# Graph aggregation layer followed by a top-two mixture-of-experts feed-forward layer

A Trainium2 kernel in raw Bass, and a series of changes to it. Each change is traced through the code, then its result is given.

The first phase walks the tokens in tiles of 128 rows, four tiles to a group: the scalar engine normalises rows, the tensor engine aggregates neighbours and applies the GNN weights, and the vector engine adds the result into `X`, takes the second set of statistics and routes each token. The sync engine transposes the normalised rows for scoring, and the Pool engine scatters them into per-expert lists in DRAM. The second phase walks blocks of 256 list rows through `hidden`, `gelus`, `cut`, `output` and `results`, with two buffers per stage, and scatters the results into `parts`. A last loop adds the two gated parts into `X` and stores it. Order between engines comes from counted semaphores, as does much of the order within one, and the steady part of each phase is a hardware loop with unrolled ends.

## The inputs

The reference program's inputs, by name, type and shape:

~~~text
x: float32 [128, 64, 256]
adj: int32 [64, 64]
L0_gnn_W: float32 [256, 512]
L0_gnn_b: float32 [256]
L0_ffn_Wg: float32 [256, 8]
L0_ffn_bg: float32 [8]
L0_ffn_W1: float32 [8, 256, 384]
L0_ffn_b1: float32 [8, 384]
L0_ffn_W2: float32 [8, 384, 256]
L0_ffn_b2: float32 [8, 256]
~~~

## The kernel

This version passes the check below. Parts that the changes do not touch are left out, as marked.

~~~python
def build(nc, x, adj, adj_t, gnn_wt, gnn_b, wg, bg, w1, b1_t, w2, b2, consts_f, consts_h, out):
    from contextlib import ExitStack
    import concourse.bass as bass
    from concourse import mybir
    F32, F16, BF16 = mybir.dt.float32, mybir.dt.float16, mybir.dt.bfloat16
    I32, U32 = mybir.dt.int32, mybir.dt.uint32
    ALU = mybir.AluOpType
    ACT = mybir.ActivationFunctionType
    AX_X = mybir.AxisListType.X
    ds = bass.ds
    P = 128
    B, NODES, D = x.shape
    TOKENS = B * NODES
    TILES = TOKENS // P
    EXPERTS, _, H = w1.shape
    GROUP = 4
    GROUPS = TILES // GROUP
    DC, HC = D // P, H // P
    EPS = 1e-5
    X_SCALE = 256.0
    W_SCALE = 1024.0
    H_SCALE = 64.0
    BLOCK = 256
    HALVES = BLOCK // P
    LIST_ROWS = TOKENS + BLOCK
    BLOCKS = 2 * TOKENS // BLOCK + EXPERTS
    ZERO_LIST = EXPERTS * LIST_ROWS
    ROWS = ZERO_LIST + BLOCK
    ROW32 = D + EXPERTS
    ROW16 = 2 * ROW32
    NOWHERE = 1 << 20
    RING = 4 * GROUP
    WCOLS = DC * H
    WRING = 4
# ... lines 35 to 41 left out
    NCF = col
    lists = nc.dram_tensor("lists", [ROWS, ROW32], I32).ap()
    lists16 = lists.bitcast(F16)
    parts = nc.dram_tensor("parts", [2 * TOKENS, D], F32).ap()
    with ExitStack() as ctx:
        def sb(name, shape, dt):
            return ctx.enter_context(nc.sbuf_tensor(name, shape, dt))
        def sem(name):
            return ctx.enter_context(nc.semaphore(name))
        bank = [ctx.enter_context(nc.psum_tensor(f"bank{i}", [P, 512], F32)) for i in range(8)]
# ... lines 52 to 57 left out
        X = sb("X", [P, TILES * D], F32)
        cf = sb("cf", [P, NCF], F32)
        ch = sb("ch", [P, 2 * P], F16)
        def const(name):
            a, n = cols[name]
            return cf[:, a:a + n]
# ... lines 64 to 120 left out
        skip = sb("skip", [P, EXPERTS], F32)
        passed = sb("passed", [P, BLOCKS * EXPERTS], F32)
        skipped = sb("skipped", [P, BLOCKS * EXPERTS], F32)
        owner_f = sb("owner_f", [P, BLOCKS], F32)
        start_f = sb("start_f", [P, 2 * BLOCKS], F32)
        owner = sb("owner", [P, BLOCKS], I32)
        weights_at = sb("weights_at", [P, BLOCKS], I32)
        start = sb("start", [P, BLOCKS], I32)
        list_end = sb("list_end", [P, EXPERTS], I32)
        zeros = sb("zeros", [P, HALVES * ROW32], I32)
        xT = sb("xT", [P, 2 * 2 * DC * BLOCK], F16)
        dest = sb("dest", [P, 2 * HALVES], I32)
        HCOLS = 2 * HC * BLOCK
# ... lines 134 to 137 left out
        CR = 4
# ... lines 139 to 210 left out
        N_CONST = 11
        def in_loop(s):
            return not isinstance(s, int)
        def has(s, g):
            return in_loop(s) or 0 <= g < GROUPS
        def has_tile(s, t):
            return in_loop(s) or 0 <= t < TILES
        def wait(eng, semaphore, value):
            if not isinstance(value, int) or value > 0:
                eng.wait_ge(semaphore, value)
        def apart(eng, s):
            if in_loop(s):
                eng.sem_inc(s_apart, 1)
        def ring(g):
            return (g % (RING // GROUP)) * GROUP
        block = ctx.enter_context(nc.Block())
        @block.sync
        def _(sp):
            sp.dma_start(X3[:, 0:GROUP, :], x_dram[:, 0:GROUP, :]).then_inc(s_x, 16)
# ... lines 230 to 236 left out
                sp.dma_start(X3[:, g * GROUP:(g + 1) * GROUP, :],
                             x_dram[:, g * GROUP:(g + 1) * GROUP, :]).then_inc(s_x, 16)
            def transposes(g):
                for j in range(GROUP):
                    t = g * GROUP + j
                    sp.wait_ge(s_lo2, t + 1)
                    apart(sp, g)
                    wait(sp, s_sp, t - GROUP + 1)
                    apart(sp, g)
                    sp.dma_start_transpose(
                        gT[:, j * 2 * D:(j + 1) * 2 * D].rearrange("p (c t) -> p c t", t=P),
                        row16[:, ds((ring(g) + j) * ROW16, 2 * D)]).then_inc(s_gT[j], 16)
            def load_and_transpose(g):
                sp.wait_ge(s_x, (g + 4) * 16)
                sp.dma_start(X3[:, ds((g + 4) * GROUP, GROUP), :],
                             x_dram[:, ds((g + 4) * GROUP, GROUP), :]).then_inc(s_x, 16)
                transposes(g)
# ... lines 254 to 263 left out
                             zeros[:, :]).then_inc(s_pad, 16)
            sp.dma_start(lists[ZERO_LIST:ROWS, :].rearrange("(p h) c -> p (h c)", h=HALVES),
                         zeros[:, :]).then_inc(s_pad, 16)
            sp.wait_ge(s_pad, 16 * (EXPERTS + 1))
            sp.wait_ge(s_listed, 1)
            sp.wait_ge(s_tables, 2)
            def load_rows(b, k):
                r = sp.value_load(start[0:1, ds(b, 1)], min_val=0, max_val=ROWS - BLOCK)
                wait(sp, s_hp, HC * (b - 1))
                sp.dma_start_transpose(
                    xT[:, k * 2 * DC * BLOCK:(k + 1) * 2 * DC * BLOCK]
                    .rearrange("p (c t) -> p c t", t=BLOCK),
                    lists16[ds(r, BLOCK), 0:2 * D]).then_inc(s_xT[k], 16)
            def load_dest(b, k, n):
                r = sp.value_load(start[0:1, ds(b, 1)], min_val=0, max_val=ROWS - BLOCK)
                e = sp.value_load(owner[0:1, ds(b, 1)], min_val=0, max_val=EXPERTS - 1)
                wait(sp, s_part[k], 16 * HALVES * n)
                sp.dma_start(dest[:, k * HALVES:(k + 1) * HALVES],
                             lists[ds(r, BLOCK), ds(e + D, 1)].rearrange("(h p) c -> p (h c)", p=P),
                             allow_slow_non_contiguous=True).then_inc(s_dest[k], 16)
            load_rows(0, 0)
            load_rows(1, 1)
            load_rows(2, 0)
            load_dest(0, 0, 0)
            load_rows(3, 1)
            load_dest(1, 1, 0)
            with sp.Fori(2, BLOCKS // 2) as n:
                load_rows(2 * n, 0)
                load_dest(2 * n - 2, 0, n - 1)
                load_rows(2 * n + 1, 1)
                load_dest(2 * n - 1, 1, n - 1)
            load_dest(BLOCKS - 2, 0, BLOCKS // 2 - 1)
            load_dest(BLOCKS - 1, 1, BLOCKS // 2 - 1)
            for k in range(2):
                sp.wait_ge(s_part[k], 16 * HALVES * (BLOCKS // 2))
            ranks = parts.rearrange("(r t p) d -> p r t d", p=P, r=2)
            def part_load(g, k):
                wait(sp, s_sum, (g - CR + 1) * GROUP)
                a = k * 2 * GROUP * D
                for r in range(2):
                    sp.dma_start(pt[:, a + r * GROUP * D:a + (r + 1) * GROUP * D]
                                 .rearrange("p (t d) -> p t d", d=D),
                                 ranks[:, r, ds(g * GROUP, GROUP), :]).then_inc(s_pt[k], 16)
# ... lines 307 to 312 left out
        def _(pool):
# ... lines 314 to 319 left out
            def w_load(k):
                e, which = k % EXPERTS, k // EXPERTS
                src = (w1_dram, w2_dram)[which][:, e]
                a = (k % WRING) * WCOLS
                pool.dma_start(w_in[:, a:a + WCOLS].rearrange("p (c h) -> p c h", h=src.shape[2]),
                               src).then_inc(s_w[k % WRING], 16)
            for k in range(WRING):
                w_load(k)
            pool.wait_ge(s_const, 16 * N_CONST)
            m = const("mask")
            nc.gpsimd.tensor_copy(bpart[:, 0:D], bb[:, :]).then_inc(s_bias, 1)
# ... lines 331 to 365 left out
            def scatters(g, k):
                pool.wait_ge(s_place, g + 1)
                apart(pool, g)
                for j in range(GROUP):
                    slot = k * GROUP + j
                    for r in range(2):
                        pool.indirect_dma_start(
                            out=lists,
                            out_offset=bass.IndirectOffsetOnAxis(
                                ap=place[:, 2 * slot + r:2 * slot + r + 1], axis=0),
                            in_=row[:, slot * ROW32:(slot + 1) * ROW32], in_offset=None,
                        ).then_inc(s_scat[k], 16)
            NR = RING // GROUP
            PER = 16 * 2 * GROUP
            def scattered(n, k):
                pool.wait_ge(s_scat[k], PER * (n + 1))
                pool.sem_inc(s_free, 1)
# ... lines 383 to 386 left out
            with pool.Fori(1, GROUPS // NR) as n:
                scatters(n * NR, 0)
                scattered(n - 1, NR - 1)
                for k in range(1, NR):
                    scatters(n * NR + k, k)
                    scattered(n, k - 1)
            pool.wait_ge(s_scat[NR - 1], PER * (GROUPS // NR))
            pool.sem_inc(s_listed, 1)
            def part_scatter(b, k, n):
                pool.wait_ge(s_dest[k], 16 * (n + 1))
                pool.wait_ge(s_y, b + 1)
                apart(pool, b)
                for h in range(HALVES):
                    i = k * HALVES + h
                    pool.indirect_dma_start(
                        out=parts,
                        out_offset=bass.IndirectOffsetOnAxis(ap=dest[:, i:i + 1], axis=0),
                        in_=y[:, i * D:(i + 1) * D], in_offset=None,
                        bounds_check=2 * TOKENS - 1, oob_is_err=False,
                    ).then_inc(s_part[k], 16)
# ... lines 407 to 410 left out
        def _(act):
            act.dma_start(cf[:, :], consts_f).then_inc(s_const, 16)
            act.dma_start(ch[:, :], consts_h).then_inc(s_const, 16)
            act.dma_start(gw[:, :].rearrange("p (c o) -> p c o", o=D),
                          gnn_wt.rearrange("(c p) o -> p c o", p=P)).then_inc(s_const, 16)
            act.dma_start(bb[:, :], gnn_b.partition_broadcast(P)).then_inc(s_const, 16)
            act.dma_start(wg_f[:, :].rearrange("p (c e) -> p c e", e=EXPERTS),
                          wg.rearrange("(c p) e -> p c e", p=P)).then_inc(s_const, 16)
            act.dma_start(b1s[:, :], b1_t).then_inc(s_const, 16)
            act.dma_start(b2s[:, :], b2.rearrange("x e -> (x e)").partition_broadcast(P)).then_inc(s_const, 16)
            for j in range(GROUP - 1):
                act.dma_start(bg4[:, j * EXPERTS:(j + 1) * EXPERTS], bg.partition_broadcast(P)).then_inc(s_const, 16)
            act.dma_start(bg4[:, (GROUP - 1) * EXPERTS:], bg.partition_broadcast(P)).then_inc(s_const, 16)
            act.wait_ge(s_const, 16 * N_CONST)
            def step(s, j):
                tau = GROUP * s + j
                if j == 3 and has(s, s + 1):
                    g = s + 1
                    act.wait_ge(s_mv1, GROUP * (g + 1))
                    nc.scalar.activation(sd1[:, :], mv1[:, 1:2 * GROUP:2], ACT.Sqrt,
                                         bias=const("eps"), scale=1.0 / X_SCALE ** 2).then_inc(s_sd1, 1)
                if j == 2 and has(s, s - 1):
                    g = s - 1
                    act.wait_ge(s_mv2, GROUP * (g + 1))
                    nc.scalar.activation(sd2[:, :], mv2[:, 1:2 * GROUP:2], ACT.Sqrt,
                                         bias=const("eps"), scale=1.0 / X_SCALE ** 2).then_inc(s_sd2, 1)
                if has_tile(s, tau):
                    k = j % 2
                    src = X[:, ds(tau * D, D)]
                    act.wait_ge(s_nm1, s + 1)
                    wait(act, s_lo1, tau - 1)
                    wait(act, s_nbp, tau - 1)
                    nc.scalar.activation(xf1[:, k * D:(k + 1) * D], src, ACT.Identity,
                                         bias=nm1[:, ds(tau, 1)], scale=rs1[:, ds(tau, 1)])
                    nc.scalar.activation(xn1[:, k * 2 * D:k * 2 * D + D], src, ACT.Identity,
                                         bias=nm1[:, ds(tau, 1)], scale=rs1[:, ds(tau, 1)]).then_inc(s_hi1, 1)
                if has_tile(s, tau - 1):
                    k = (j + 1) % 2
                    act.wait_ge(s_nbp, tau)
                    wait(act, s_gnn, tau - 2)
                    nc.scalar.activation(z[:, k * 2 * D:(k + 1) * 2 * D], ps_nb[k][:, :], ACT.Copy,
                                         scale=1.0 / X_SCALE).then_inc(s_z, 1)
                if has_tile(s, tau - 7):
                    t = tau - 7
                    g, jj = (s - 2, j + 1) if j < 3 else (s - 1, 0)
                    k = (j + 1) % 2
                    src = X[:, ds(t * D, D)]
                    act.wait_ge(s_nm2, g + 1)
                    wait(act, s_lo2, t - 1)
                    wait(act, s_free, g - RING // GROUP + 1)
                    nc.scalar.activation(xf2[:, k * D:(k + 1) * D], src, ACT.Identity,
                                         bias=nm2[:, ds(t, 1)], scale=rs2[:, ds(t, 1)])
                    nc.scalar.activation(row16[:, ds((ring(g) + jj) * ROW16, D)], src, ACT.Identity,
                                         bias=nm2[:, ds(t, 1)], scale=rs2[:, ds(t, 1)]).then_inc(s_hi2, 1)
            for s in range(-1, 6):
                for j in range(GROUP):
                    step(s, j)
            with act.Fori(6, GROUPS - 1) as s:
                for j in range(GROUP):
                    step(s, j)
            for s in range(GROUPS - 1, GROUPS + 2):
                for j in range(GROUP):
                    step(s, j)
            def gelus(b, k):
                e = act.value_load(owner[0:1, ds(b, 1)], min_val=0, max_val=EXPERTS - 1)
                for c in range(HC):
                    act.wait_ge(s_hp, HC * b + c + 1)
                    wait(act, s_hl, HC * (b - 2) + c + 1)
                    a = (k * HC + c) * BLOCK
                    nc.scalar.activation(hf[:, a:a + BLOCK], ps_h[k][c][:, 0:BLOCK], ACT.Gelu,
                                         bias=b1s[:, ds(e * HC + c, 1)],
                                         scale=1.0 / (X_SCALE * W_SCALE)).then_inc(s_gelu, 1)
# ... lines 483 to 489 left out
            with act.Fori(0, GROUPS) as g:
                act.wait_ge(s_sum, GROUP * (g + 1))
                act.dma_start(out_dram[:, ds(g * GROUP, GROUP), :],
                              X3[:, ds(g * GROUP, GROUP), :]).then_inc(s_out, 16)
            act.wait_ge(s_out, 16 * GROUPS)
        @block.tensor
        def _(pe):
            mm = nc.tensor.matmul
            pe.wait_ge(s_const, 16 * N_CONST)
            pe.wait_ge(s_nb, 1)
            mm(ps_place[:, 0:P], ones, nb[:, 0:P], start=True, stop=True).then_inc(s_degp, 1)
            pe.wait_ge(s_deg, 1)
            pe.wait_ge(s_nb, 2)
            pe.wait_ge(s_bias, 9)
            pe.wait_ge(s_wgr, 1)
            def step(s, j):
                tau = GROUP * s + j
                if has_tile(s, tau):
                    k = j % 2
                    pe.wait_ge(s_lo1, tau + 1)
                    wait(pe, s_z, tau - 1)
                    for c in range(DC):
                        for part in range(2):
                            a = k * 2 * D + part * D + c * P
                            last = mm(ps_nb[k][:, c * 2 * P:(c + 1) * 2 * P], xn1[:, a:a + P], nb[:, :],
                                      start=part == 0, stop=part == 1)
                    last.then_inc(s_nbp, 1)
                if has_tile(s, tau - 1):
                    k = (j + 1) % 2
                    o = ps_gnn[k][:, 0:D]
                    pe.wait_ge(s_z, tau)
                    wait(pe, s_x1, tau - 2)
                    mm(o, deg_rows[:, :], bias_rows[:, :], start=True, stop=False)
                    for c in range(DC):
                        a = k * 2 * D + c * 2 * P
                        mm(o, z[:, a:a + P], gw[:, (DC + c) * D:(DC + c + 1) * D], start=False, stop=False)
                        last = mm(o, z[:, a + P:a + 2 * P], gw[:, c * D:(c + 1) * D],
                                  start=False, stop=c == DC - 1)
                    last.then_inc(s_gnn, 1)
                if j == 0 and has(s, s - 4):
                    g = s - 4
                    pe.wait_ge(s_chose, g + 1)
                    n = EXPERTS
                    mm(ps_place[:, 0:GROUP * n], below, chose[:, :], start=True, stop=False)
                    for i in range(GROUP):
                        mm(ps_place[:, i * n:(i + 1) * n], ones, before[:, :], start=False, stop=False)
                        for q in range(i):
                            last = mm(ps_place[:, i * n:(i + 1) * n], ones, chose[:, q * n:(q + 1) * n],
                                      start=False, stop=(i, q) == (GROUP - 1, GROUP - 2))
                    last.then_inc(s_pp, 1)
                if has_tile(s, tau - 11):
                    t = tau - 11
                    g, jj = (s - 3, j + 1) if j < 3 else (s - 2, 0)
                    pe.wait_ge(s_gT[jj], 16 * (g + 1))
                    wait(pe, s_score, g)
                    o = ps_score[:, jj * EXPERTS:(jj + 1) * EXPERTS]
                    for c in range(DC):
                        hi = gT[:, jj * 2 * D + c * P:jj * 2 * D + (c + 1) * P]
                        lo = gT[:, jj * 2 * D + D + c * P:jj * 2 * D + D + (c + 1) * P]
                        wh = wg_h[:, c * EXPERTS:(c + 1) * EXPERTS]
                        wl = wg_h[:, (DC + c) * EXPERTS:(DC + c + 1) * EXPERTS]
                        mm(o, hi, wl, start=c == 0, stop=False)
                        mm(o, lo, wh, start=False, stop=False)
                        last = mm(o, hi, wh, start=False, stop=c == DC - 1)
                    last.then_inc(s_sp, 1)
            for s in range(0, 4):
                for j in range(GROUP):
# ... lines 557 to 560 left out
            for s in range(GROUPS, GROUPS + 4):
                for j in range(GROUP):
                    step(s, j)
            pe.wait_ge(s_place, GROUPS)
            mm(ps_place[:, 0:EXPERTS], ones, before[:, :], start=True, stop=True).then_inc(s_cntp, 1)
            def hidden(b, k, n):
                w0 = pe.value_load(weights_at[0:1, ds(b, 1)], min_val=0, max_val=(EXPERTS - 1) * WCOLS)
                pe.wait_ge(s_xT[k], 16 * (n + 1))
                for h in range(HC):
                    wait(pe, s_gelu, HC * (b - 2) + h + 1)
                    o = ps_h[k][h][:, 0:BLOCK]
                    for c in range(DC):
                        a = k * 2 * DC * BLOCK + c * BLOCK
                        hi, lo = xT[:, a:a + BLOCK], xT[:, a + DC * BLOCK:a + (DC + 1) * BLOCK]
                        w = ds(w0 + (c * H + h * P), P)
                        mm(o, w1l[:, w], hi, start=c == 0, stop=False)
                        mm(o, w1h[:, w], lo, start=False, stop=False)
                        last = mm(o, w1h[:, w], hi, start=False, stop=c == DC - 1)
                    last.then_inc(s_hp, 1)
            def output(b, k):
                w0 = pe.value_load(weights_at[0:1, ds(b, 1)], min_val=0, max_val=(EXPERTS - 1) * WCOLS)
                wait(pe, s_y, b - 1)
                for h in range(HC):
                    pe.wait_ge(s_hl, HC * b + h + 1)
                    w = ds(w0 + h * D, D)
                    for left, right in ((hl, w2h), (hh, w2h), (hh, w2l)):
                        for m in range(HALVES):
                            a = (k * HC + h) * BLOCK + m * P
                            last = mm(ps_y[k][:, m * D:(m + 1) * D], left[:, a:a + P], right[:, w],
                                      start=(h, m) == (0, 0) and left is hl,
                                      stop=(h, m) == (HC - 1, 1) and right is w2l,
                                      skip_group_check=True)
                last.then_inc(s_yp, 1)
            pe.wait_ge(s_tables, 2)
            pe.wait_ge(s_wl, 2 * EXPERTS)
            hidden(0, 0, 0)
            hidden(1, 1, 0)
            output(0, 0)
            hidden(2, 0, 1)
            output(1, 1)
            hidden(3, 1, 1)
            output(2, 0)
            with pe.Fori(2, BLOCKS // 2) as n:
                hidden(2 * n, 0, n)
                output(2 * n - 1, 1)
                hidden(2 * n + 1, 1, n)
                output(2 * n, 0)
            output(BLOCKS - 1, 1)
        @block.vector
        def _(dve):
            v = nc.vector
            dve.wait_ge(s_const, 16 * N_CONST)
            dve.wait_ge(s_adj, 64)
            v.tensor_copy(nb[:, 0:P], adjt_i[:, :]).then_inc(s_nb, 1)
            v.tensor_copy(adj_f[:, :], adj_i[:, :]).then_inc(s_setup, 1)
            v.tensor_scalar(wg_s[:, :], wg_f[:, :], W_SCALE, None, ALU.mult).then_inc(s_setup, 1)
            v.memset(before[:, :], 0.0)
            dve.wait_ge(s_setup, 1)
            v.tensor_reduce(deg[:, :], adj_f[:, :], AX_X, ALU.add).then_inc(s_setup, 1)
            NW = DC * EXPERTS
            dve.wait_ge(s_setup, 2)
            v.tensor_copy(wg_h[:, 0:NW], wg_s[:, :]).then_inc(s_setup, 1)
            dve.wait_ge(s_setup, 3)
            v.tensor_scalar(nb[:, P:2 * P], const("ident"), deg[:, 0:1], None, ALU.mult).then_inc(s_nb, 1)
            dve.wait_ge(s_setup, 4)
            v.tensor_tensor(wg_h[:, NW:2 * NW], wg_s[:, :], wg_h[:, 0:NW], ALU.subtract).then_inc(s_wgr, 1)
            dve.wait_ge(s_degp, 1)
            v.tensor_scalar(deg_rows[:, :], ps_place[:, 0:P], const("mask3"), None, ALU.mult).then_inc(s_deg, 1)
            def step(s, j):
                tau = GROUP * s + j
                if j == 3 and has(s, s - 3):
                    g = s - 3
                    dve.wait_ge(s_sp, GROUP * (g + 1))
                    v.scalar_tensor_tensor(
                        out=score[:, :], in0=ps_score[:, 0:GROUP * EXPERTS],
                        scalar=1.0 / (X_SCALE * W_SCALE), in1=bg4[:, :],
                        op0=ALU.mult, op1=ALU.add).then_inc(s_score, 1)
                if has_tile(s, tau):
                    k = j % 2
                    dve.wait_ge(s_hi1, tau + 1)
                    v.tensor_tensor(xn1[:, k * 2 * D + D:(k + 1) * 2 * D], xf1[:, k * D:(k + 1) * D],
                                    xn1[:, k * 2 * D:k * 2 * D + D], ALU.subtract).then_inc(s_lo1, 1)
                if has_tile(s, tau - 2):
                    k = j % 2
                    xt = X[:, ds((tau - 2) * D, D)]
                    dve.wait_ge(s_gnn, tau - 1)
                    v.tensor_tensor(xt, ps_gnn[k][:, 0:D], xt, ALU.add).then_inc(s_x1, 1)
                if j == 3 and has(s, s + 1):
                    g = s + 1
                    dve.wait_ge(s_sd1, g + 1)
                    v.reciprocal(rs1[:, ds(g * GROUP, GROUP)], sd1[:, :]).then_inc(s_rs1, 1)
                if j == 2 and has(s, s - 1):
                    g = s - 1
                    dve.wait_ge(s_sd2, g + 1)
                    v.reciprocal(rs2[:, ds(g * GROUP, GROUP)], sd2[:, :]).then_inc(s_rs2, 1)
                if has_tile(s, tau + 5):
                    g, jj = (s + 1, j + 1) if j < 3 else (s + 2, 0)
                    dve.wait_ge(s_x, 16 * (g + 1))
                    v.bn_stats(stat1[:, (jj % 2) * 6:(jj % 2) * 6 + 6],
                               X[:, ds((tau + 5) * D, D)]).then_inc(s_bn1, 1)
                if j == 3 and has(s, s + 1):
                    g = s + 1
                    dve.wait_ge(s_rs1, g + 1)
                    v.scalar_tensor_tensor(
                        out=nm1[:, ds(g * GROUP, GROUP)], in0=mv1[:, 0:2 * GROUP:2], scalar=-1.0,
                        in1=rs1[:, ds(g * GROUP, GROUP)], op0=ALU.mult, op1=ALU.mult).then_inc(s_nm1, 1)
                if has_tile(s, tau - 2):
                    jj = (j + 2) % 4
                    dve.wait_ge(s_x1, tau - 1)
                    apart(dve, s)
                    v.bn_stats(stat2[:, (jj % 2) * 6:(jj % 2) * 6 + 6],
                               X[:, ds((tau - 2) * D, D)]).then_inc(s_bn2, 1)
                if j == 2 and has(s, s - 1):
                    g = s - 1
                    dve.wait_ge(s_rs2, g + 1)
                    v.scalar_tensor_tensor(
                        out=nm2[:, ds(g * GROUP, GROUP)], in0=mv2[:, 0:2 * GROUP:2], scalar=-1.0,
                        in1=rs2[:, ds(g * GROUP, GROUP)], op0=ALU.mult, op1=ALU.mult).then_inc(s_nm2, 1)
                if has_tile(s, tau + 5):
                    jj = (j + 1) % 4
                    if j == 3:
                        wait(dve, s_nm1, s + 2)
                    dve.wait_ge(s_bn1, tau + 6)
                    apart(dve, s)
                    v.bn_aggr(mv1[:, 2 * jj:2 * jj + 2], stat1[:, (jj % 2) * 6:(jj % 2) * 6 + 6]).then_inc(s_mv1, 1)
                if has_tile(s, tau - 8):
                    t = tau - 8
                    g, jj = s - 2, j
                    k = j % 2
                    a = (ring(g) + jj) * ROW16
                    dve.wait_ge(s_hi2, t + 1)
                    v.tensor_tensor(row16[:, ds(a + D, D)], xf2[:, k * D:(k + 1) * D],
                                    row16[:, ds(a, D)], ALU.subtract).then_inc(s_lo2, 1)
                if has_tile(s, tau - 2):
                    jj = (j + 2) % 4
                    if j == 2:
                        wait(dve, s_nm2, s)
                    dve.wait_ge(s_bn2, tau - 1)
                    apart(dve, s)
                    v.bn_aggr(mv2[:, 2 * jj:2 * jj + 2], stat2[:, (jj % 2) * 6:(jj % 2) * 6 + 6]).then_inc(s_mv2, 1)
                if j == 3 and has(s, s - 3):
                    choose(s - 3)
                if j == 1 and has(s, s - 4):
                    find_places(s - 4)
            def choose(g):
# ... lines 706 to 708 left out
                for i in range(GROUP):
                    last = v.max(best[:, 8 * i:8 * i + 8], score[:, n * i:n * (i + 1)])
                last.then_inc(s_route, 1)
                dve.wait_ge(s_route, 5 * g + 1)
                apart(dve, g)
                for i in range(GROUP):
                    last = v.max_index(best_i[:, 8 * i:8 * i + 8], best[:, 8 * i:8 * i + 8],
                                       score[:, n * i:n * (i + 1)])
                last.then_inc(s_route, 1)
                b3 = best[:, :].rearrange("p (t k) -> p t k", k=8)
                v.tensor_tensor(gap[:, ds(g * GROUP, GROUP)], b3[:, :, 1], b3[:, :, 0], ALU.subtract)
# ... lines 720 to 740 left out
            def const_token(g):
                a, _ = cols["token"]
                return cf[:, ds(g * GROUP + a, GROUP)]
            def find_places(g):
# ... lines 745 to 751 left out
                v.tensor_tensor(place2[:, :].rearrange("p (t r e) -> p t r e", r=2, e=n),
                                chose2[:, :].rearrange("p (t r e) -> p t r e", r=2, e=n),
                                place_e[:, :].rearrange("p (t e) -> p t e", e=n).unsqueeze(2)
                                .to_broadcast([P, GROUP, 2, n]), ALU.mult).then_inc(s_step, 1)
                dve.wait_ge(s_step, 3 * g + 2)
                v.tensor_reduce(place_f[:, :], place2[:, :].rearrange("p (q e) -> p q e", e=n), AX_X,
# ... lines 758 to 770 left out
            dve.wait_ge(s_cntp, 1)
            v.tensor_copy(count[:, :], ps_place[:, 0:n]).then_inc(s_tab, 1)
            dve.wait_ge(s_tab, 1)
            v.tensor_tensor(list_end[:, :], count[:, :], const("list_start")[:, 0:n], ALU.add).then_inc(s_tables, 1)
            v.tensor_tensor(full[:, :].rearrange("p (e k) -> p e k", k=most),
                            count[:, :].unsqueeze(2).to_broadcast([P, n, most]),
                            const("whole").rearrange("p (e k) -> p e k", k=most), ALU.is_gt).then_inc(s_tab, 1)
            dve.wait_ge(s_tab, 2)
            v.tensor_reduce(nblk[:, :], full[:, :].rearrange("p (e k) -> p e k", k=most), AX_X,
                            ALU.add).then_inc(s_tab, 1)
            dve.wait_ge(s_tab, 3)
            v.tensor_tensor_scan(cum[:, :], nblk[:, :], const("zero"), 0.0, ALU.add, ALU.add).then_inc(s_tab, 1)
            v.tensor_scalar(skip[:, :], nblk[:, :], -float(BLOCK), float(LIST_ROWS), ALU.mult,
                            ALU.add).then_inc(s_tab, 1)
            dve.wait_ge(s_tab, 5)
            p3 = passed[:, :].rearrange("p (b e) -> p b e", e=n)
            v.tensor_tensor(p3, cum[:, :].unsqueeze(1).to_broadcast([P, BLOCKS, n]),
                            const("block").unsqueeze(2).to_broadcast([P, BLOCKS, n]),
                            ALU.is_le).then_inc(s_tab, 1)
            dve.wait_ge(s_tab, 6)
            v.tensor_tensor(skipped[:, :].rearrange("p (b e) -> p b e", e=n), p3,
                            skip[:, :].unsqueeze(1).to_broadcast([P, BLOCKS, n]), ALU.mult).then_inc(s_tab, 1)
            v.tensor_reduce(owner_f[:, :], p3, AX_X, ALU.add).then_inc(s_tab, 1)
            dve.wait_ge(s_tab, 7)
            v.tensor_reduce(start_f[:, 0:BLOCKS], skipped[:, :].rearrange("p (b e) -> p b e", e=n), AX_X,
                            ALU.add).then_inc(s_tab, 1)
            dve.wait_ge(s_tab, 8)
            v.tensor_scalar(owner[:, :], owner_f[:, :], float(EXPERTS - 1), None, ALU.min).then_inc(s_tab, 1)
            dve.wait_ge(s_tab, 10)
            v.tensor_scalar(weights_at[:, :], owner[:, :], float(WCOLS), None, ALU.mult).then_inc(s_tab, 1)
            v.tensor_tensor(start_f[:, BLOCKS:2 * BLOCKS], start_f[:, 0:BLOCKS], const("block_row"),
                            ALU.add).then_inc(s_tab, 1)
            dve.wait_ge(s_tab, 12)
            v.tensor_scalar(start[:, :], start_f[:, BLOCKS:2 * BLOCKS], float(ZERO_LIST), None,
                            ALU.min).then_inc(s_tables, 1)
            def cut(b, k):
                for c in range(HC):
                    a = (k * HC + c) * BLOCK
                    dve.wait_ge(s_gelu, HC * b + c + 1)
                    wait(dve, s_yp, b - 1)
                    v.tensor_scalar(hh[:, a:a + BLOCK], hf[:, a:a + BLOCK], H_SCALE, None,
                                    ALU.mult).then_inc(s_hh, 1)
                    dve.wait_ge(s_hh, HC * b + c + 1)
                    v.scalar_tensor_tensor(out=hl[:, a:a + BLOCK], in0=hf[:, a:a + BLOCK],
                                           scalar=H_SCALE, in1=hh[:, a:a + BLOCK],
                                           op0=ALU.mult, op1=ALU.subtract).then_inc(s_hl, 1)
            def results(b, k, n):
                e = dve.value_load(owner[0:1, ds(b, 1)], min_val=0, max_val=EXPERTS - 1)
                dve.wait_ge(s_yp, b + 1)
                wait(dve, s_part[k], 16 * HALVES * n)
                a = k * HALVES * D
                v.scalar_tensor_tensor(
                    out=y[:, a:a + HALVES * D].rearrange("p (h d) -> p h d", d=D),
                    in0=ps_y[k][:, :].rearrange("p (h d) -> p h d", d=D),
                    scalar=1.0 / (H_SCALE * W_SCALE),
                    in1=b2s[:, ds(e * D, D)].unsqueeze(1).to_broadcast([P, HALVES, D]),
                    op0=ALU.mult, op1=ALU.add).then_inc(s_y, 1)
            dve.wait_ge(s_tables, 2)
            cut(0, 0)
            cut(1, 1)
            results(0, 0, 0)
            cut(2, 0)
            results(1, 1, 0)
            cut(3, 1)
            results(2, 0, 1)
            with dve.Fori(2, BLOCKS // 2) as n:
                cut(2 * n, 0)
                results(2 * n - 1, 1, n - 1)
                cut(2 * n + 1, 1)
                results(2 * n, 0, n)
            results(BLOCKS - 1, 1, BLOCKS // 2 - 1)
            dve.wait_ge(s_ge, 1)
            v.tensor_scalar(gd[:, :], ge[:, :], 1.0, None, ALU.add).then_inc(s_gate, 1)
            dve.wait_ge(s_gate, 1)
            v.reciprocal(g0[:, :], gd[:, :]).then_inc(s_gate, 1)
            dve.wait_ge(s_gate, 2)
            v.tensor_tensor(g1[:, :], g0[:, :], ge[:, :], ALU.mult).then_inc(s_gate, 1)
            dve.wait_ge(s_gate, 3)
            def sums(g, k, n):
                dve.wait_ge(s_pt[k], 32 * (n + 1))
                for r, gate in ((0, g0), (1, g1)):
                    for j in range(GROUP):
                        a = (k * 2 + r) * GROUP * D + j * D
                        xt = X[:, ds((g * GROUP + j) * D, D)]
                        if r == 1:
                            dve.wait_ge(s_sum0, GROUP * g + j + 1)
                        v.scalar_tensor_tensor(
                            out=xt, in0=pt[:, a:a + D], scalar=gate[:, ds(g * GROUP + j, 1)], in1=xt,
                            op0=ALU.mult, op1=ALU.add).then_inc(s_sum0 if r == 0 else s_sum, 1)
            with dve.Fori(0, GROUPS // CR) as n:
                for k in range(CR):
                    sums(n * CR + k, k, n)
def host_constants(tokens, experts, group, block):
# ... lines 864 to 868 left out
    def rows(a):
        return np.broadcast_to(np.asarray(a, np.float32).reshape(1, -1), (p, np.size(a)))
    parts = [
        np.eye(p, dtype=np.float32),
        rows(np.tile(np.arange(experts), 2 * group)),
        rows(np.tile(np.arange(experts) * list_rows, group)),
# ... lines 875 to 879 left out
        rows(np.tile(np.arange(tokens // block) * block, experts)),
# ... lines 881 to 886 left out
def kernel(x, adj, L0_gnn_W, L0_gnn_b, L0_ffn_Wg, L0_ffn_bg, L0_ffn_W1, L0_ffn_b1, L0_ffn_W2, L0_ffn_b2):
# ... lines 888 to 906 left out
    args = {k: nc.dram_tensor(f"in_{k}", a.shape, mybir.dt.from_np(a.dtype), kind="ExternalInput").ap()
            for k, a in arrays.items()}
    out = nc.dram_tensor("out_x", x.shape, mybir.dt.float32, kind="ExternalOutput").ap()
# ... lines 910 to 913 left out
~~~

## The check

Each version is built for the chip and then run in the instruction-level simulator with its race detector on. The run must end, and the outputs must be finite and agree with the reference within bounds. A version can fail by a data race (a PSUM bank conflict among them), a semaphore race, a deadlock, NaN or inf, wrong values, a read of memory that it has not written, or a refusal by the build. The simulator fills memory that was never written with NaN and refuses most reads of bytes that still belong to an earlier tile.

## Change 1, to the kernel above

~~~diff
--- before.py
+++ after.py
@@ -462,10 +462,10 @@
                                          bias=nm2[:, ds(t, 1)], scale=rs2[:, ds(t, 1)])
                     nc.scalar.activation(row16[:, ds((ring(g) + jj) * ROW16, D)], src, ACT.Identity,
                                          bias=nm2[:, ds(t, 1)], scale=rs2[:, ds(t, 1)]).then_inc(s_hi2, 1)
-            for s in range(-1, 6):
+            for s in range(-1, 5):
                 for j in range(GROUP):
                     step(s, j)
-            with act.Fori(6, GROUPS - 1) as s:
+            with act.Fori(5, GROUPS - 1) as s:
                 for j in range(GROUP):
                     step(s, j)
             for s in range(GROUPS - 1, GROUPS + 2):
@@ -564,7 +564,7 @@
             pe.wait_ge(s_place, GROUPS)
             mm(ps_place[:, 0:EXPERTS], ones, before[:, :], start=True, stop=True).then_inc(s_cntp, 1)
             def hidden(b, k, n):
-                w0 = pe.value_load(weights_at[0:1, ds(b, 1)], min_val=0, max_val=(EXPERTS - 1) * WCOLS)
+                e = pe.value_load(owner[0:1, ds(b, 1)], min_val=0, max_val=EXPERTS - 1)
                 pe.wait_ge(s_xT[k], 16 * (n + 1))
                 for h in range(HC):
                     wait(pe, s_gelu, HC * (b - 2) + h + 1)
@@ -572,24 +572,23 @@
                     for c in range(DC):
                         a = k * 2 * DC * BLOCK + c * BLOCK
                         hi, lo = xT[:, a:a + BLOCK], xT[:, a + DC * BLOCK:a + (DC + 1) * BLOCK]
-                        w = ds(w0 + (c * H + h * P), P)
+                        w = ds(e * WCOLS + (c * H + h * P), P)
                         mm(o, w1l[:, w], hi, start=c == 0, stop=False)
                         mm(o, w1h[:, w], lo, start=False, stop=False)
                         last = mm(o, w1h[:, w], hi, start=False, stop=c == DC - 1)
                     last.then_inc(s_hp, 1)
             def output(b, k):
-                w0 = pe.value_load(weights_at[0:1, ds(b, 1)], min_val=0, max_val=(EXPERTS - 1) * WCOLS)
+                e = pe.value_load(owner[0:1, ds(b, 1)], min_val=0, max_val=EXPERTS - 1)
                 wait(pe, s_y, b - 1)
-                for h in range(HC):
-                    pe.wait_ge(s_hl, HC * b + h + 1)
-                    w = ds(w0 + h * D, D)
-                    for left, right in ((hl, w2h), (hh, w2h), (hh, w2l)):
-                        for m in range(HALVES):
-                            a = (k * HC + h) * BLOCK + m * P
-                            last = mm(ps_y[k][:, m * D:(m + 1) * D], left[:, a:a + P], right[:, w],
-                                      start=(h, m) == (0, 0) and left is hl,
-                                      stop=(h, m) == (HC - 1, 1) and right is w2l,
-                                      skip_group_check=True)
+                for m in range(HALVES):
+                    o = ps_y[k][:, m * D:(m + 1) * D]
+                    for h in range(HC):
+                        pe.wait_ge(s_hl, HC * b + h + 1)
+                        a = (k * HC + h) * BLOCK + m * P
+                        w = ds(e * WCOLS + h * D, D)
+                        mm(o, hl[:, a:a + P], w2h[:, w], start=h == 0, stop=False)
+                        mm(o, hh[:, a:a + P], w2l[:, w], start=False, stop=False)
+                        last = mm(o, hh[:, a:a + P], w2h[:, w], start=False, stop=h == HC - 1)
                 last.then_inc(s_yp, 1)
             pe.wait_ge(s_tables, 2)
             pe.wait_ge(s_wl, 2 * EXPERTS)
@@ -797,10 +796,9 @@
             dve.wait_ge(s_tab, 8)
             v.tensor_scalar(owner[:, :], owner_f[:, :], float(EXPERTS - 1), None, ALU.min).then_inc(s_tab, 1)
             dve.wait_ge(s_tab, 10)
-            v.tensor_scalar(weights_at[:, :], owner[:, :], float(WCOLS), None, ALU.mult).then_inc(s_tab, 1)
             v.tensor_tensor(start_f[:, BLOCKS:2 * BLOCKS], start_f[:, 0:BLOCKS], const("block_row"),
                             ALU.add).then_inc(s_tab, 1)
-            dve.wait_ge(s_tab, 12)
+            dve.wait_ge(s_tab, 11)
             v.tensor_scalar(start[:, :], start_f[:, BLOCKS:2 * BLOCKS], float(ZERO_LIST), None,
                             ALU.min).then_inc(s_tables, 1)
             def cut(b, k):
@@ -829,11 +827,7 @@
             cut(0, 0)
             cut(1, 1)
             results(0, 0, 0)
-            cut(2, 0)
-            results(1, 1, 0)
-            cut(3, 1)
-            results(2, 0, 1)
-            with dve.Fori(2, BLOCKS // 2) as n:
+            with dve.Fori(1, BLOCKS // 2) as n:
                 cut(2 * n, 0)
                 results(2 * n - 1, 1, n - 1)
                 cut(2 * n + 1, 1)
~~~

The change starts two loops earlier, drops the `weights_at` computation in favour of `owner` times `WCOLS`, and reorders `output` to finish one half before the next. Two things are to be checked: whether each half's sum in `ps_y` survives the other half's `start` in the same bank, and whether the waits on `s_tab` and `s_tables` still cover every write to `owner` and `start_f` before its read.

Both halves lie in `ps_y[k]`, and the new order runs every `h` of `m = 0` before any matmul of `m = 1`. The `start` at `m = 1`, `h = 0` clears the bank's written bits. The Trainium skill's PSUM page says that this clears bits and leaves data, and half 0 receives no further matmul. Its sum stays, and half 1 overwrites on clear bits. `s_yp` rises on the last matmul of half 1; matmuls complete in program order, so it covers half 0 too.

On `s_tab`, `start_f[:, 0:BLOCKS]` is the ninth increment and `owner` the tenth, and `dve.wait_ge(s_tab, 10)` covers both. With `weights_at` gone, the upper half of `start_f` is the eleventh; `start` waits for 11 and then raises `s_tables` to 2. The tensor engine reads `owner` only behind `pe.wait_ge(s_tables, 2)`.

The earlier loop starts meet no negative count: at `s = 5` the lowest `s_free` value is 3 - 4 + 1 = 0, and `results(2 * n - 1, 1, n - 1)` at `n = 1` waits for 0 on `s_part[1]`.

Verdict: it passes the check.

Result: the version passed the check.

## Change 2, on top of change 1

~~~diff
--- before.py
+++ after.py
@@ -124,7 +124,6 @@
         owner_f = sb("owner_f", [P, BLOCKS], F32)
         start_f = sb("start_f", [P, 2 * BLOCKS], F32)
         owner = sb("owner", [P, BLOCKS], I32)
-        weights_at = sb("weights_at", [P, BLOCKS], I32)
         start = sb("start", [P, BLOCKS], I32)
         list_end = sb("list_end", [P, EXPERTS], I32)
         zeros = sb("zeros", [P, HALVES * ROW32], I32)
@@ -267,33 +266,23 @@
             sp.wait_ge(s_pad, 16 * (EXPERTS + 1))
             sp.wait_ge(s_listed, 1)
             sp.wait_ge(s_tables, 2)
-            def load_rows(b, k):
+            def block_loads(b, k, n):
                 r = sp.value_load(start[0:1, ds(b, 1)], min_val=0, max_val=ROWS - BLOCK)
+                e = sp.value_load(owner[0:1, ds(b, 1)], min_val=0, max_val=EXPERTS - 1)
                 wait(sp, s_hp, HC * (b - 1))
                 sp.dma_start_transpose(
                     xT[:, k * 2 * DC * BLOCK:(k + 1) * 2 * DC * BLOCK]
                     .rearrange("p (c t) -> p c t", t=BLOCK),
                     lists16[ds(r, BLOCK), 0:2 * D]).then_inc(s_xT[k], 16)
-            def load_dest(b, k, n):
-                r = sp.value_load(start[0:1, ds(b, 1)], min_val=0, max_val=ROWS - BLOCK)
-                e = sp.value_load(owner[0:1, ds(b, 1)], min_val=0, max_val=EXPERTS - 1)
                 wait(sp, s_part[k], 16 * HALVES * n)
                 sp.dma_start(dest[:, k * HALVES:(k + 1) * HALVES],
                              lists[ds(r, BLOCK), ds(e + D, 1)].rearrange("(h p) c -> p (h c)", p=P),
                              allow_slow_non_contiguous=True).then_inc(s_dest[k], 16)
-            load_rows(0, 0)
-            load_rows(1, 1)
-            load_rows(2, 0)
-            load_dest(0, 0, 0)
-            load_rows(3, 1)
-            load_dest(1, 1, 0)
-            with sp.Fori(2, BLOCKS // 2) as n:
-                load_rows(2 * n, 0)
-                load_dest(2 * n - 2, 0, n - 1)
-                load_rows(2 * n + 1, 1)
-                load_dest(2 * n - 1, 1, n - 1)
-            load_dest(BLOCKS - 2, 0, BLOCKS // 2 - 1)
-            load_dest(BLOCKS - 1, 1, BLOCKS // 2 - 1)
+            block_loads(0, 0, 0)
+            block_loads(1, 1, 0)
+            with sp.Fori(1, BLOCKS // 2) as n:
+                block_loads(2 * n, 0, n)
+                block_loads(2 * n + 1, 1, n)
             for k in range(2):
                 sp.wait_ge(s_part[k], 16 * HALVES * (BLOCKS // 2))
             ranks = parts.rearrange("(r t p) d -> p r t d", p=P, r=2)
@@ -595,11 +584,7 @@
             hidden(0, 0, 0)
             hidden(1, 1, 0)
             output(0, 0)
-            hidden(2, 0, 1)
-            output(1, 1)
-            hidden(3, 1, 1)
-            output(2, 0)
-            with pe.Fori(2, BLOCKS // 2) as n:
+            with pe.Fori(1, BLOCKS // 2) as n:
                 hidden(2 * n, 0, n)
                 output(2 * n - 1, 1)
                 hidden(2 * n + 1, 1, n)
@@ -639,16 +624,16 @@
                     dve.wait_ge(s_hi1, tau + 1)
                     v.tensor_tensor(xn1[:, k * 2 * D + D:(k + 1) * 2 * D], xf1[:, k * D:(k + 1) * D],
                                     xn1[:, k * 2 * D:k * 2 * D + D], ALU.subtract).then_inc(s_lo1, 1)
-                if has_tile(s, tau - 2):
-                    k = j % 2
-                    xt = X[:, ds((tau - 2) * D, D)]
-                    dve.wait_ge(s_gnn, tau - 1)
+                if has_tile(s, tau - 1):
+                    k = (j + 1) % 2
+                    xt = X[:, ds((tau - 1) * D, D)]
+                    dve.wait_ge(s_gnn, tau)
                     v.tensor_tensor(xt, ps_gnn[k][:, 0:D], xt, ALU.add).then_inc(s_x1, 1)
                 if j == 3 and has(s, s + 1):
                     g = s + 1
                     dve.wait_ge(s_sd1, g + 1)
                     v.reciprocal(rs1[:, ds(g * GROUP, GROUP)], sd1[:, :]).then_inc(s_rs1, 1)
-                if j == 2 and has(s, s - 1):
+                if j == 1 and has(s, s - 1):
                     g = s - 1
                     dve.wait_ge(s_sd2, g + 1)
                     v.reciprocal(rs2[:, ds(g * GROUP, GROUP)], sd2[:, :]).then_inc(s_rs2, 1)
@@ -663,13 +648,13 @@
                     v.scalar_tensor_tensor(
                         out=nm1[:, ds(g * GROUP, GROUP)], in0=mv1[:, 0:2 * GROUP:2], scalar=-1.0,
                         in1=rs1[:, ds(g * GROUP, GROUP)], op0=ALU.mult, op1=ALU.mult).then_inc(s_nm1, 1)
-                if has_tile(s, tau - 2):
-                    jj = (j + 2) % 4
-                    dve.wait_ge(s_x1, tau - 1)
+                if has_tile(s, tau - 1):
+                    jj = (j + 3) % 4
+                    dve.wait_ge(s_x1, tau)
                     apart(dve, s)
                     v.bn_stats(stat2[:, (jj % 2) * 6:(jj % 2) * 6 + 6],
-                               X[:, ds((tau - 2) * D, D)]).then_inc(s_bn2, 1)
-                if j == 2 and has(s, s - 1):
+                               X[:, ds((tau - 1) * D, D)]).then_inc(s_bn2, 1)
+                if j == 1 and has(s, s - 1):
                     g = s - 1
                     dve.wait_ge(s_rs2, g + 1)
                     v.scalar_tensor_tensor(
@@ -682,19 +667,19 @@
                     dve.wait_ge(s_bn1, tau + 6)
                     apart(dve, s)
                     v.bn_aggr(mv1[:, 2 * jj:2 * jj + 2], stat1[:, (jj % 2) * 6:(jj % 2) * 6 + 6]).then_inc(s_mv1, 1)
-                if has_tile(s, tau - 8):
-                    t = tau - 8
-                    g, jj = s - 2, j
-                    k = j % 2
+                if has_tile(s, tau - 7):
+                    t = tau - 7
+                    g, jj = (s - 2, j + 1) if j < 3 else (s - 1, 0)
+                    k = (j + 1) % 2
                     a = (ring(g) + jj) * ROW16
                     dve.wait_ge(s_hi2, t + 1)
                     v.tensor_tensor(row16[:, ds(a + D, D)], xf2[:, k * D:(k + 1) * D],
                                     row16[:, ds(a, D)], ALU.subtract).then_inc(s_lo2, 1)
-                if has_tile(s, tau - 2):
-                    jj = (j + 2) % 4
-                    if j == 2:
+                if has_tile(s, tau - 1):
+                    jj = (j + 3) % 4
+                    if j == 1:
                         wait(dve, s_nm2, s)
-                    dve.wait_ge(s_bn2, tau - 1)
+                    dve.wait_ge(s_bn2, tau)
                     apart(dve, s)
                     v.bn_aggr(mv2[:, 2 * jj:2 * jj + 2], stat2[:, (jj % 2) * 6:(jj % 2) * 6 + 6]).then_inc(s_mv2, 1)
                 if j == 3 and has(s, s - 3):
~~~

The change merges the row and destination loads into `block_loads`, shortens the unrolled block heads, and moves several vector steps one tile or one `j` earlier. Two things are to be checked: whether the vector wait on `s_sd2` at `j == 1` is met by scalar work not depending on later vector steps, and whether the `s_part` wait inside `block_loads` never holds back rows its own release needs.

At `j == 1` of group `s` the vector engine waits for `s_sd2` at `s`. The scalar engine raises it at the head of step `j == 2`, behind `s_mv2` at `4s`; tile `4s - 1` is now aggregated at vector `j == 0`. Scalar step `j == 1` comes first. It needs `s_nbp` at `4s + 1`, resting on `s_lo1` from vector `j == 0`, `s_nm2` at `s - 1`, and `s_lo2` at `4s - 7`, whose tile `4s - 8` is subtracted in vector step `4s - 1`. All of these precede the vector wait, and `wait(dve, s_nm2, s)` still holds `bn_aggr` until `nm2` has read `mv2`.

For block `b = 2n + k`, `block_loads` issues the row transpose before it waits for `s_part[k]` at `32n`, which is two scatters of 16 for each block of the same `k` up to `b - 2`. That release needs the destinations of `b - 2`, `output(b - 2)`, which follows `hidden(b - 1)` on the tensor engine, and `results(b - 2)`, which follows `cut(b - 1)`. Rows through `b - 1` and destinations through `b - 2` were issued by earlier calls. Only the destinations of `b` and what follows them, with rows from `b + 1`, are held back, and the release uses none of them.

Verdict: it passes the check.

Result: the version passed the check.

## Change 3, on top of change 2

~~~diff
--- before.py
+++ after.py
@@ -418,7 +418,7 @@
                     act.wait_ge(s_mv1, GROUP * (g + 1))
                     nc.scalar.activation(sd1[:, :], mv1[:, 1:2 * GROUP:2], ACT.Sqrt,
                                          bias=const("eps"), scale=1.0 / X_SCALE ** 2).then_inc(s_sd1, 1)
-                if j == 2 and has(s, s - 1):
+                if j == 1 and has(s, s - 1):
                     g = s - 1
                     act.wait_ge(s_mv2, GROUP * (g + 1))
                     nc.scalar.activation(sd2[:, :], mv2[:, 1:2 * GROUP:2], ACT.Sqrt,
@@ -439,10 +439,10 @@
                     wait(act, s_gnn, tau - 2)
                     nc.scalar.activation(z[:, k * 2 * D:(k + 1) * 2 * D], ps_nb[k][:, :], ACT.Copy,
                                          scale=1.0 / X_SCALE).then_inc(s_z, 1)
-                if has_tile(s, tau - 7):
-                    t = tau - 7
-                    g, jj = (s - 2, j + 1) if j < 3 else (s - 1, 0)
-                    k = (j + 1) % 2
+                if has_tile(s, tau - 6):
+                    t = tau - 6
+                    g, jj = (s - 2, j + 2) if j < 2 else (s - 1, j - 2)
+                    k = j % 2
                     src = X[:, ds(t * D, D)]
                     act.wait_ge(s_nm2, g + 1)
                     wait(act, s_lo2, t - 1)
@@ -677,8 +677,6 @@
                                     row16[:, ds(a, D)], ALU.subtract).then_inc(s_lo2, 1)
                 if has_tile(s, tau - 1):
                     jj = (j + 3) % 4
-                    if j == 1:
-                        wait(dve, s_nm2, s)
                     dve.wait_ge(s_bn2, tau)
                     apart(dve, s)
                     v.bn_aggr(mv2[:, 2 * jj:2 * jj + 2], stat2[:, (jj % 2) * 6:(jj % 2) * 6 + 6]).then_inc(s_mv2, 1)
~~~

The change moves the scalar engine's `sd2` to `j == 1` and its `row16` write one tile earlier, and removes the vector wait on `s_nm2` before `bn_aggr`. Two things are to be checked: whether `nm2` has read `mv2` before `bn_aggr` overwrites it without that wait, and whether the earlier writes to `xf2` and `row16` still follow the last reads of those slots.

At vector `j == 1` the queue holds, in order, `bn_stats` into `stat2`, which raises `s_bn2` to `tau`; the `nm2` instruction, which reads `mv2[:, 0:2 * GROUP:2]`; and later `bn_aggr` into `mv2`. There `jj = (j + 3) % 4` is 0, so columns 0 and 1 are written, and column 0 is one that `nm2` reads. The remaining wait, `dve.wait_ge(s_bn2, tau)`, is met by an instruction ahead of `nm2`. The `s_bn1` wait between them is too. The `s_hi2` wait concerns tile `4s - 6`, whose write needed `s_nm2` only at `s - 1`, one short; at `s = 1`, where `nm2` first runs, that tile does not exist. Nothing shows that the read is complete.

The queue is strict FIFO, and the Trainium skill's VectorE page measures harm for a read after a write, not this write after a read; the rule broken is the detector's.

For the second place, `wait(act, s_lo2, t - 1)` covers tile `t - 2`, last in the `xf2` slot, and `s_free` guards `row16`. Both hold, but the write to `mv2` races.

Verdict: it fails with a data race.

Result: the version failed with a data race.

~~~text
RaceCondition: Single-core race (core 0)
WRITE(mv2) without proper synchronization with prior op READ(mv2) which is DVE instruction #56, but this WRITE is only synchronized with DVE instructions through #55.
Prior Instruction I-3204 : DVE TensorScalarPtr wait:S[s_rs2]>=1 out=[dt.float32@nm2_set:[[64, 128], [1, 4]]] in=[dt.float32@mv2_set:[[8, 128], [2, 4]], -1, dt.float32@rs2_set:[[64, 128], [1, 4]]] op0=AluOpType.mult reverse0=False op1=AluOpType.mult reverse1=False apply_transpose=False is_tensor_scalar_addr=False is_scalar_tensor_tensor=True is_tensor_tensor_scan=False negate_second_output=False  update:S[s_nm2]++1
Current Instruction I-3208 : DVE BNStatsAggregate wait:S[s_bn2]>=5 out=[dt.float32@mv2_set:[[8, 128], [1, 2]]] in=[dt.float32@stat2_set:[[12, 128], [1, 6]]]  update:S[s_mv2]++1
~~~

## Change 4, on top of change 2

~~~diff
--- before.py
+++ after.py
@@ -219,7 +219,7 @@
                 eng.wait_ge(semaphore, value)
         def apart(eng, s):
             if in_loop(s):
-                eng.sem_inc(s_apart, 1)
+                eng.wait_ge(s_const, 16 * N_CONST)
         def ring(g):
             return (g % (RING // GROUP)) * GROUP
         block = ctx.enter_context(nc.Block())
@@ -418,7 +418,7 @@
                     act.wait_ge(s_mv1, GROUP * (g + 1))
                     nc.scalar.activation(sd1[:, :], mv1[:, 1:2 * GROUP:2], ACT.Sqrt,
                                          bias=const("eps"), scale=1.0 / X_SCALE ** 2).then_inc(s_sd1, 1)
-                if j == 2 and has(s, s - 1):
+                if j == 1 and has(s, s - 1):
                     g = s - 1
                     act.wait_ge(s_mv2, GROUP * (g + 1))
                     nc.scalar.activation(sd2[:, :], mv2[:, 1:2 * GROUP:2], ACT.Sqrt,
@@ -439,10 +439,10 @@
                     wait(act, s_gnn, tau - 2)
                     nc.scalar.activation(z[:, k * 2 * D:(k + 1) * 2 * D], ps_nb[k][:, :], ACT.Copy,
                                          scale=1.0 / X_SCALE).then_inc(s_z, 1)
-                if has_tile(s, tau - 7):
-                    t = tau - 7
-                    g, jj = (s - 2, j + 1) if j < 3 else (s - 1, 0)
-                    k = (j + 1) % 2
+                if has_tile(s, tau - 6):
+                    t = tau - 6
+                    g, jj = (s - 2, j + 2) if j < 2 else (s - 1, j - 2)
+                    k = j % 2
                     src = X[:, ds(t * D, D)]
                     act.wait_ge(s_nm2, g + 1)
                     wait(act, s_lo2, t - 1)
~~~

The change makes `apart` wait on `s_const` instead of incrementing `s_apart`, and moves the scalar engine's `sd2` and `row16` write earlier. Two things are to be checked: whether a wait on `s_const` keeps the neighbouring loop-valued waits and instructions separate as the increment did, and whether the earlier `row16` write has its `nm2` values and free `xf2` and `row16` slots without a circular wait.

`N_CONST` is 11, and the scalar engine opens its stream with eleven DMAs on `s_const`, 176 in all, issued behind no wait. `apart` now emits a wait for that integer on the same engine and at the same point as the increment. One semaphore instruction still stands between a loop-valued wait and its neighbour, as between `dve.wait_ge(s_bn2, tau)` and `bn_aggr`. Those waits keep their places and counts, and 176 always arrives, so nothing new can block.

At scalar `j == 1`, `sd2` needs `s_mv2` at `4s`; tile `4s - 1` is aggregated at vector `j == 0`. Vector `j == 1` then raises `s_nm2` to `s`, and the first row of group `s - 1`, `jj = 0`, is written at scalar `j == 2`. Its `xf2` slot was last read for tile `t - 2`, covered by `wait(act, s_lo2, t - 1)` and subtracted one vector step earlier.

Its `row16` slot needs `s_free` at `s - 4`. The last of these, for group `s - 5`, follows `scatters` of group `s - 4`, whose places `find_places(s - 4)` computes at vector `j == 1`. None of these waits needs work queued behind it, and `wait(dve, s_nm2, s)` still guards `mv2`.

Verdict: it passes the check.

Result: the version passed the check.

## Change 5, on top of change 2

~~~diff
--- before.py
+++ after.py
@@ -239,7 +239,6 @@
                 for j in range(GROUP):
                     t = g * GROUP + j
                     sp.wait_ge(s_lo2, t + 1)
-                    apart(sp, g)
                     wait(sp, s_sp, t - GROUP + 1)
                     apart(sp, g)
                     sp.dma_start_transpose(
@@ -418,7 +417,7 @@
                     act.wait_ge(s_mv1, GROUP * (g + 1))
                     nc.scalar.activation(sd1[:, :], mv1[:, 1:2 * GROUP:2], ACT.Sqrt,
                                          bias=const("eps"), scale=1.0 / X_SCALE ** 2).then_inc(s_sd1, 1)
-                if j == 2 and has(s, s - 1):
+                if j == 1 and has(s, s - 1):
                     g = s - 1
                     act.wait_ge(s_mv2, GROUP * (g + 1))
                     nc.scalar.activation(sd2[:, :], mv2[:, 1:2 * GROUP:2], ACT.Sqrt,
@@ -439,10 +438,10 @@
                     wait(act, s_gnn, tau - 2)
                     nc.scalar.activation(z[:, k * 2 * D:(k + 1) * 2 * D], ps_nb[k][:, :], ACT.Copy,
                                          scale=1.0 / X_SCALE).then_inc(s_z, 1)
-                if has_tile(s, tau - 7):
-                    t = tau - 7
-                    g, jj = (s - 2, j + 1) if j < 3 else (s - 1, 0)
-                    k = (j + 1) % 2
+                if has_tile(s, tau - 6):
+                    t = tau - 6
+                    g, jj = (s - 2, j + 2) if j < 2 else (s - 1, j - 2)
+                    k = j % 2
                     src = X[:, ds(t * D, D)]
                     act.wait_ge(s_nm2, g + 1)
                     wait(act, s_lo2, t - 1)
~~~

The change removes the `apart` between the `s_lo2` and `s_sp` waits in `transposes`, and moves the scalar engine's `sd2` and `row16` write earlier. Two things are to be checked: whether the loop-valued waits on `s_lo2` and `s_sp` may stand next to each other, and whether the earlier `row16` write has its `nm2` values and free `xf2` and `row16` slots without a circular wait.

In `transposes`, `sp.wait_ge(s_lo2, t + 1)` says that both halves of tile `t` are in `row16`, and `wait(sp, s_sp, t - GROUP + 1)` says that the scores of tile `t - 4` have read the same `gT` slot. Both counts only rise, so passing one and then the other proves both, and `apart(sp, g)` still stands before the DMA. `part_scatter` has this very form on the Pool engine: `pool.wait_ge(s_dest[k], 16 * (n + 1))`, `pool.wait_ge(s_y, b + 1)`, `apart`, then DMAs. Two such waits may therefore be neighbours.

Scalar `sd2` at `j == 1` needs `s_mv2` at `4s`, and vector `j == 0` aggregates tile `4s - 1`. Vector `j == 1` then raises `s_nm2` to `s`, one step before scalar `j == 2` writes the first row of group `s - 1`. For `xf2`, `s_lo2` at `t - 1` covers tile `t - 2`, the slot's last user, subtracted in vector step `tau - 1`.

For `row16`, `s_free` at `s - 4` ends with group `s - 5`, released behind the scatters of group `s - 4`, whose places come from `find_places(s - 4)` at vector `j == 1`. All needs lie in earlier steps, so no circle forms.

Verdict: it passes the check.

Result: the version passed the check.
